# A change to a kernel

A Trainium2 kernel in raw Bass. Each change is traced through the code before it is run; then its result is given, and at the end why.

## The inputs

From the reference program:

~~~python
kernel_name = 'mk_decoder_preln_d1_seqx_r8_6ef2df'
~~~

The reference program's inputs, by name, type and shape:

~~~text
x: float32 [8, 256, 128]
ctx_1024: float32 [8, 1601, 128]
mask_Bx1x1xS2_ff0: float32 [8, 1, 1, 1601]
L0_attn_Wq: float32 [128, 128]
L0_attn_Wk: float32 [128, 128]
L0_attn_Wv: float32 [128, 128]
L0_attn_Wo: float32 [128, 128]
L0_attn_rel_emb: float32 [32, 16]
L0_xattn_cq_w: float32 [128, 128]
L0_xattn_cq_b: float32 [128]
L0_xattn_ck_w: float32 [128, 128]
L0_xattn_ck_b: float32 [128]
L0_xattn_cv_w: float32 [128, 128]
L0_xattn_cv_b: float32 [128]
L0_xattn_co_w: float32 [128, 128]
L0_xattn_co_b: float32 [128]
L0_xattn_co_g: float32 [128]
L0_xattn_co_be: float32 [128]
L0_xattn_sq_w: float32 [128, 128]
L0_xattn_sq_b: float32 [128]
L0_xattn_sk_w: float32 [128, 128]
L0_xattn_sk_b: float32 [128]
L0_xattn_sv_w: float32 [128, 128]
L0_xattn_sv_b: float32 [128]
L0_xattn_so_w: float32 [128, 128]
L0_xattn_so_b: float32 [128]
L0_xattn_so_g: float32 [128]
L0_xattn_so_be: float32 [128]
L0_xattn_fi_w: float32 [128, 512]
L0_xattn_fi_b: float32 [512]
L0_xattn_fo_w: float32 [512, 128]
L0_xattn_fo_b: float32 [128]
L0_xattn_fo_g: float32 [128]
L0_xattn_fo_be: float32 [128]
L0_ffn_w_gate: float32 [128, 8]
L0_ffn_w_gate_up: float32 [8, 128, 1024]
L0_ffn_w_down: float32 [8, 512, 128]
~~~

## The kernel

This version passes the check below. Parts that the changes do not touch are left out, as marked.

~~~python
import numpy as np
import concourse.bass as bass
from concourse import mybir
from contextlib import ExitStack
F32 = mybir.dt.float32
F32R = mybir.dt.float32r
BF16 = mybir.dt.bfloat16
U32 = mybir.dt.uint32
ALU = mybir.AluOpType
ACT = mybir.ActivationFunctionType
AX = mybir.AxisListType
B, S, D = 8, 256, 128
H, HD = 16, 8
NCTX = 1601
TOK = B * S
# ... lines 16 to 18 left out
TERMS_Q = (0, 0, 0, 1, 1, 2)
TERMS_K = (0, 1, 2, 0, 1, 0)
TROWS = 2 * HD
ROW_M, ROW_MASK = TROWS * len(TERMS_Q), TROWS * len(TERMS_Q) + 3
K_RUNS = ((0, 3), (3 * TROWS, 2), (5 * TROWS, 1))
ONES = float(np.array([0x3F803F80], np.uint32).view(np.float32)[0])
SCALE = float(HD) ** -0.5
# ... lines 26 to 28 left out
EPS = 1e-5
# ... lines 30 to 49 left out
class Build:
    def __init__(self, nc, ins, out):
        self.nc, self.ins, self.out = nc, ins, out
        self.stack = ExitStack()
        self.names = 0
        self.sems = []
# ... lines 56 to 58 left out
    def sem(self, name, stack):
        self.names += 1
        if not self.sems:
            stack.callback(self.clear)
        self.sems.append(self.nc.alloc_semaphore(f"{name}_{self.names}"))
        return self.sems[-1]
# ... lines 65 to 67 left out
        self.sems = []
def allocate(k):
    nc = k.nc
    k.X = k.sb("X", [128, NT, D])
    k.Y = k.sb("Y", [128, NT, D])
    k.CAT = k.sb("CAT", [128, TOK])
    k.XT = k.sb("XT", [128, TOK])
    k.WQK = k.sb("WQK", [128, 6, D])
    k.WVO = k.sb("WVO", [128, 6, D])
    k.LATE = k.sb("LATE", [128, 2 * FF + len(ROW) * D])
    k.FI = k.LATE[:, 0:FF]
    k.FO = k.LATE[:, FF:2 * FF].rearrange("p (f n) -> p f n", f=FT)
    k.ROWS = k.LATE[:, 2 * FF:].rearrange("p (r n) -> p r n", r=len(ROW))
    k.COLS = k.sb("COLS", [128, 12])
    k.ID = k.sb("ID", [128, 128])
# ... lines 83 to 85 left out
    k.STAT = k.sb("STAT", [128, NT, 6])
    k.MV = k.sb("MV", [128, NT, 2])
    k.RSTD = k.sb("RSTD", [128, NT])
    k.HALF = k.sb("HALF", [128, NT])
    k.BANK = [k.stack.enter_context(nc.psum_tensor(f"bank{i}", [128, 512], F32)) for i in range(8)]
    k.RING = [bank[:, :] for bank in k.BANK]
    k.PO, k.PX = k.BANK[6], k.BANK[7]
    def dram(name, shape, dt):
        return nc.dram_tensor(name, shape, dt, kind="Internal")
    k.dU = dram("bias_parts", [2, H, NREL], F32)
    k.dQ = [dram(f"q_parts{i}", [3, 2, HD, PAIRS, TOK], BF16) for i in range(3)]
    k.dK = [dram(f"k_parts{i}", [3, 2, HD, PAIRS, TOK], BF16) for i in range(3)]
# ... lines 98 to 100 left out
ROW = {n: i for i, n in enumerate(["cv_b", "co_b", "co_g", "co_be", "sv_b", "so_b", "so_g", "so_be",
                                   "fo_b", "fo_g", "fo_be"])}
COL = {"cq": 0, "ck": 1, "sq": 2, "sk": 3, "fi": 4}
WQ = {"A": 0, "C": 2, "S": 4}
# ... lines 105 to 107 left out
    return bass.AP(tensor=k.ins["fills"].tensor, offset=int(ones) * (TOK // 2),
                   ap=[[0, n] for n in shape] + [[1, TOK // 2]])
def phase_setup(k):
    nc, I = k.nc, k.ins
# ... lines 112 to 213 left out
def phase_norm(k, src, dst, then_transpose=True):
    nc = k.nc
    with ExitStack() as st:
        stats = k.sem("stats", st)
        meanvar = k.sem("meanvar", st)
        eps_added = k.sem("eps_added", st)
        rstd = k.sem("rstd", st)
        normed = k.sem("normed", st)
# ... lines 222 to 225 left out
        def _(v):
            def statistics(g):
                for t in range(4 * g, 4 * g + 4):
                    nc.vector.bn_stats(k.STAT[:, t, :], src[:, t, :]).then_inc(stats, 1)
                for t in range(4 * g, 4 * g + 4):
                    v.wait_ge(stats, t + 1)
                    nc.vector.bn_aggr(k.MV[:, t, :], k.STAT[:, t, :]).then_inc(meanvar, 1)
            def variance(g):
                v.wait_ge(meanvar, 4 * (g + 1))
                nc.vector.tensor_scalar(k.RSTD[:, 4 * g:4 * g + 4], k.MV[:, 4 * g:4 * g + 4, 1], EPS, None,
                                        ALU.add).then_inc(eps_added, 1)
            statistics(0)
            variance(0)
            for g in range(NG):
# ... lines 240 to 242 left out
                v.wait_ge(rstd, g + 1)
                for t in range(4 * g, 4 * g + 4):
                    nc.vector.tensor_scalar(dst[:, t, :], src[:, t, :], k.MV[:, t, 0:1], k.RSTD[:, t:t + 1],
                                            ALU.subtract, ALU.mult).then_inc(normed, 1)
        @block.gpsimd
        def _(pl):
            for g in range(NG):
                four = slice(4 * g, 4 * g + 4)
                pl.wait_ge(eps_added, g + 1)
                nc.gpsimd.tensor_tensor(k.RSTD[:, four], k.RSTD[:, four], k.HALF[:, four], ALU.pow).then_inc(rstd, 1)
        @block.tensor
        def _(pe):
            for g in range(NT // 4):
                pe.wait_ge(normed, 4 * (g + 1))
                for j in range(4):
                    last = nc.tensor.transpose(k.RING[g][:, 128 * j:128 * (j + 1)], dst[:, 4 * g + j, :], k.ID[:, :])
                last.then_inc(turned, 1)
        @block.scalar
        def _(act):
            for g in range(NT // 4):
                act.wait_ge(turned, g + 1)
                nc.scalar.activation(k.XT[:, 512 * g:512 * (g + 1)], k.RING[g], ACT.Copy)
def split_parts(eng, ns, sem, base, parts, x):
    ns.tensor_copy(parts[0], x).then_inc(sem, 1)
    eng.wait_ge(sem, base + 1)
    split_lower(eng, ns, sem, base + 1, parts, x)
def split_lower(eng, ns, sem, base, parts, x):
    ns.tensor_tensor(x, x, parts[0], ALU.subtract).then_inc(sem, 1)
    eng.wait_ge(sem, base + 1)
# ... lines 272 to 287 stand in the diff
    items = [(what, c) for c in range(4) for what in "qk"]
    owner = [int(i in (2, 5)) for i in range(len(items))]
    turn = [owner[:i + 1].count(owner[i]) for i in range(len(items))]
    with ExitStack() as st:
        xf = k.sb("xf", [128, 4, 512], stack=st)
        parts = k.sb("parts", [128, 2, 3, TOK], BF16, stack=st)
        projected = k.sem("projected", st)
# ... lines 295 to 298 left out
        first_stored, first_in = k.sem("first_stored", st), k.sem("first_in", st)
        block = st.enter_context(nc.Block())
        @block.tensor
        def _(pe):
            for i, (what, c) in enumerate(items):
                if i >= 4:
                    pe.wait_ge(copied, i - 3)
                nc.tensor.matmul(k.RING[4 + i % 4], k.WQK[:, wq + (what == "k"), :], k.XT[:, 512 * c:512 * (c + 1)],
                                 start=True, stop=True).then_inc(projected, 1)
# ... lines 308 to 314 left out
        def _(act):
            for i, (what, c) in enumerate(items):
                act.wait_ge(projected, i + 1)
                if i >= 4:
                    act.wait_ge(split[owner[i - 4]], 3 * turn[i - 4])
                bias = (bq if what == "q" else bk)
                for out in (xf[:, i % 4, :], parts[:, int(what == "k"), 0, 512 * c:512 * (c + 1)]):
                    last = nc.scalar.activation(out, k.RING[4 + i % 4], ACT.Identity,
                                                bias=k.COLS[:, bias:bias + 1] if bias is not None else 0.0,
                                                scale=SCALE if what == "q" else 1.0)
# ... lines 325 to 353 left out
        def _(sp):
            made = 0
            if name == "S":
# ... lines 357 to 359 left out
                sp.dma_start(k.KP[ROW_MASK:ROW_MASK + 3, :, :].bitcast(F32), zeros(k, [3, PAIRS])).then_inc(stored, 16)
                made += 1
            for i, (what, c) in enumerate(items):
                sp.wait_ge(split[owner[i]], 3 * turn[i])
                dram = (k.dQ if what == "q" else k.dK)[n].ap().rearrange("a s d p n -> (s d p) a n")
                sp.dma_start(dram[:, :, 512 * c:512 * (c + 1)], parts[:, int(what == "k"), :, 512 * c:512 * (c + 1)]
                             ).then_inc(stored if c else first_stored, 16)
# ... lines 367 to 373 stand in the diff
def batch_of(g):
    return divmod(g, PAIRS)
def head_sums(k, bank, slot_of, b):
    for kind in range(2):
        for parity in range(2):
            for j in range(4):
                last = k.nc.tensor.matmul(bank[32 * j:32 * j + 32, S * kind:S * (kind + 1)], k.SEL[:, kind, parity, :],
# ... lines 381 to 386 stand in the diff
    which = {"A": 0, "S": 2}[name]
    UNITS, PER_BATCH = B * PAIRS // 2, PAIRS // 2
    GRAIN, PM, SCORE = [k.BANK[0], k.BANK[1], k.PX], k.BANK[2], k.BANK[3:6]
    QK_LOADS = 16 * (2 * len(TERMS_Q) + len(K_RUNS))
    NO = 5
# ... lines 392 to 409 left out
    with ExitStack() as st:
# ... lines 411 to 418 left out
        own = k.sb("OT", [128, 2 * S], stack=st)
        PT = [xt[:, i, :] for i in range(4)] + [y[:, i, :] for i in range(4)]
        OT = more + [own[:, :]]
        MG = k.sb("MG", [128, 3, 2, 2, QT], stack=st)
        MN = k.sb("MN", [128, 3, 2, 2, QT], stack=st)
        MP = k.sb("MP", [128, 3, 8, 3], BF16, stack=st)
        REC = k.LATE[:, 8 * S:9 * S] if bias else k.sb("REC", [128, S], stack=st)[:, :]
        ZERO = k.sb("ZERO", [128, 1], stack=st)
        TOUCH = k.sb("TOUCH", [1, 8], stack=st)
        JUNK = k.sb("JUNK", [128, 4, S], BF16, stack=st) if bias else None
        def sem(n):
            return k.sem(n, st)
        grain_made, grain_read, neg_ready, max_split = (sem(n) for n in
# ... lines 432 to 438 stand in the diff
        def ot(g):
            return OT[(g // 2) % NO][:, S * (g % 2):S * (g % 2 + 1)]
        def copy_maxima(copy, eng, u):
            b, p = batch_of(2 * u)
            eng.wait_ge(m_turned, u + 1)
            copy(k.QP[ROW_M:ROW_M + 3, p:p + 2, :, b * S:(b + 1) * S],
# ... lines 445 to 447 left out
        def _(pe):
            def take_bank(what, n):
                if turn[what, n] >= 3:
# ... lines 451 to 453 left out
                    else:
                        pe.wait_ge(sums_done, m + 1)
                return grain_bank(what, n)
            def grain(u, i):
# ... lines 458 to 465 stand in the diff
                                            k.KP[:, p, b * S:(b + 1) * S], start=True, stop=True)
                last.then_inc(grain_made, 1)
            def scores(u, i):
                n, t = 4 * u + i, i % 2
                b, p = batch_of(2 * u + i // 2)
                if bias and b == 0 and t == 0:
# ... lines 472 to 478 left out
                last = nc.tensor.matmul(bank[:, :], k.KP[:, p, a:a + 128], k.QP[:, p, :, b * S:(b + 1) * S],
# ... lines 480 to 485 left out
            def values(u, i):
                pe.wait_ge(exp_done, 4 * u + 4)
                if u == 0:
                    pe.wait_ge(psum_cleared, 1)
# ... lines 490 to 501 left out
            def max_rows(u, i):
# ... lines 503 to 510 left out
            def batch_sums(b, i):
# ... lines 512 to 532 left out
        def _(v):
            nc.vector.memset(k.PO[:, :], 0.0).then_inc(psum_cleared, 1)
            def maxima(u, i):
# ... lines 536 to 556 left out
                else:
                    nc.vector.tensor_reduce(MN[:, u % 3, j, s, :], bank[:, :].rearrange("p (q n) -> p q n", q=QT),
                                            AX.X, ALU.max, negate=True).then_inc(grain_read, 1)
            def negate(u, i):
# ... lines 561 to 563 left out
                nc.vector.tensor_scalar(MN[:, u % 3, :, :, :], MG[:, u % 3, :, :, :], -1.0, None,
                                        ALU.mult).then_inc(neg_ready, 1)
            def divide(b, i):
                bank = grain_bank("c", b)
                v.wait_ge(sums_turned, b + 1)
                if b > 0:
                    v.wait_ge(sums_done, b)
                nc.vector.reciprocal(REC, bank[:, S:2 * S]).then_inc(rec_done, 1)
                v.wait_ge(rec_done, b + 1)
                nc.vector.tensor_tensor(k.CAT[:, b * S:(b + 1) * S], bank[:, 0:S], REC,
                                        ALU.mult).then_inc(sums_done, 1)
# ... lines 575 to 581 left out
        def _(pl):
            nc.gpsimd.memset(ZERO[:, :], 0.0).then_inc(zero_made, 1)
            pl.wait_ge(zero_made, 1)
            def copy(out, x):
                return nc.gpsimd.tensor_tensor(out, x, ZERO[:, :].broadcast_to(list(x.shape)), ALU.add)
            def split_maxima(u, i):
# ... lines 588 to 594 left out
                parts = [MP[:, u % 3, :, a] for a in range(3)]
                copy(parts[0], x).then_inc(max_split, 1)
                pl.wait_ge(max_split, 4 * u + 1)
                nc.gpsimd.tensor_tensor(x, x, parts[0], ALU.subtract).then_inc(max_split, 1)
                pl.wait_ge(max_split, 4 * u + 2)
                copy(parts[1], x).then_inc(max_split, 1)
                pl.wait_ge(max_split, 4 * u + 3)
                nc.gpsimd.tensor_tensor(parts[2], x, parts[1], ALU.subtract).then_inc(max_split, 1)
            run(pool_plan, {"split": split_maxima})
        @block.sync
        def _(sp):
            if bias:
# ... lines 607 to 616 stand in the diff
    what, i = ("T", "T", "K", "K", "V", "V", None, None)[p], 2 * (p % 2)
    rounds = [(what, i, 0), (what, i + 1, 0)] if what else []
    bursts = {tiles[-1]: i for i, tiles in enumerate(V_BURSTS)}
    plan = []
    for j in range(T):
        t = j + LEAD
        plan.append(("s", t % T, t // T))
# ... lines 624 to 642 left out
def cross_steps(actions, plan=cross_plan):
    for step in range(-2, B * PAIRS + 1):
        b, p = divmod(step, PAIRS)
        for what, i, ahead in plan(p):
            if what not in actions:
                continue
            if what in ("T", "K", "V"):
                if 0 <= b < LAST_BATCH:
                    actions[what](b + 1, i)
            elif what == "c":
                if b > 0:
                    actions[what](b - 1, i)
            elif 0 <= step + ahead < B * PAIRS:
                actions[what](step + ahead, i)
# ... lines 657 to 660 left out
def phase_cross(k):
    nc = k.nc
    T, N, G = NTILES, NCTX, 16
    rows = [min(128, N - 128 * t) for t in range(T)]
    CW = (NCTX + 3) // 4
    chunks = [(c * CW, min(CW, N - c * CW)) for c in range(4)]
# ... lines 667 to 669 left out
    NP, NO = 8, 10
    GRAIN, RING = k.BANK[0:4], [k.BANK[4], k.BANK[5], k.PX]
# ... lines 672 to 674 left out
    def bank_of(what, unit, i):
        return RING[turn[what, unit, i] % 3]
    fours = [list(range(t, min(t + 4, T))) for t in range(0, T, 4)]
    LOADS = 16 * (len(K_RUNS) + 1)
    Q_LOADS = 16 * 2 * len(TERMS_Q)
    with ExitStack() as st:
        VP = [k.sb(f"VP{i}", [128, T, H, HD + 1], stack=st) for i in range(2)]
        own = k.sb("PT", [128, NP - 2, 2 * S], stack=st)
        xt = k.XT[:, :].rearrange("p (r n) -> p r n", r=4)
        PT = [own[:, i, :] for i in range(NP - 2)] + [xt[:, 2, :], xt[:, 3, :]]
        KF = xt[:, 0:2, :]
        OT = k.sb("OT", [128, NO, S], stack=st)
        MG = k.sb("MG", [128, 4, 4, 4], stack=st)
        MN = k.sb("MN", [128, 4, 4], stack=st)
        MP = k.sb("MP", [128, 4, 4, 3], BF16, stack=st)
        REC = k.sb("REC", [128, S], stack=st)
        ZERO = k.sb("ZERO", [128, 1], stack=st)
# ... lines 692 to 697 stand in the diff
            return k.sem(n, st)
        m_ready, m_read = sem("m_ready"), sem("m_read")
# ... lines 700 to 712 stand in the diff
        def _(pe):
            def take_bank(what, unit, i):
                n = turn[what, unit, i]
                if n >= 3:
                    old, a, j = TURNS[n - 3]
                    if old == "s":
                        pe.wait_ge(exp_done, T * a + j + 1)
                    elif old == "m":
                        pe.wait_ge(m_rows, a + 1)
                    elif old == "c":
                        pe.wait_ge(sums_done, a + 1)
                    elif old == "T":
                        pe.wait_ge(ctx_t_taken, 4 * a + j + 1)
                    elif old == "K":
                        pe.wait_ge(k_taken, 4 * a + j + 1)
                    else:
                        pe.wait_ge(v_taken, 4 * a + j + 1)
                return RING[n % 3]
            def grain(g, u):
                n = G * g + u
                b, p = batch_of(g)
                s, qt, a, w = grains[u]
                if n >= NG:
                    pe.wait_ge(m_read, n - NG + 1)
# ... lines 737 to 744 stand in the diff
                                 k.KP[:, p, a:a + w], start=True, stop=True).then_inc(m_ready, 1)
            def scores(g, t):
                b, p = batch_of(g)
                if t == 0:
                    pe.wait_ge(m_rows, g + 1)
                bank = take_bank("s", g, t)
                nc.tensor.matmul(bank[0:rows[t], :], k.KP[:, p, 128 * t:128 * t + rows[t]],
                                 k.QP[:, p, :, b * S:(b + 1) * S], start=True, stop=True).then_inc(s_ready, 1)
            def values(g, i):
                b, p = batch_of(g)
                pe.wait_ge(exp_done, T * g + V_BURSTS[i][-1] + 1)
# ... lines 756 to 770 left out
            def max_rows(g, i):
# ... lines 772 to 777 left out
            def batch_sums(b, i):
                pe.wait_ge(o_read, PAIRS * (b + 1))
                head_sums(k, take_bank("c", b, i), lambda g: OT[:, g % NO, :], b).then_inc(sums_turned, 1)
            def turn_context(b, i):
                if i == 0:
                    pe.wait_ge(ctx_in, 32 * (b + 1))
                bank = take_bank("T", b, i)
                for j, t in enumerate(fours[i]):
                    m = rows[t]
                    last = nc.tensor.transpose(bank[:, 128 * j:128 * j + m], CN[0:m, t, :], k.ID[0:m, 0:m])
                last.then_inc(ctx_turned, 1)
            def make_keys(b, i):
                if i == 0:
                    pe.wait_ge(ctx_t_taken, 4 * (b + 1))
                bank = take_bank("K", b, i)
                a, w = chunks[i]
                nc.tensor.matmul(bank[:, 0:w], k.WQK[:, WQ["C"] + 1, :], CT[:, a:a + w],
                                 start=True, stop=True).then_inc(k_made, 1)
            def make_values(b, i):
                bank = take_bank("V", b, i)
                for j, t in enumerate(fours[i]):
                    m = rows[t]
                    last = nc.tensor.matmul(bank[0:m, 128 * j:128 * (j + 1)], CT[:, 128 * t:128 * t + m],
# ... lines 801 to 814 stand in the diff
                n = T * g + t
                act.wait_ge(s_ready, n + 1)
                if n >= NP:
                    old, tile = divmod(n - NP, T)
                    act.wait_ge(pv_done, NV * old + burst_of[tile] + 1)
                nc.scalar.activation(PT[n % NP][0:rows[t], :], bank_of("s", g, t)[0:rows[t], :],
                                     ACT.Exp).then_inc(exp_done, 1)
            def place_maxima(g, i):
                b, p = batch_of(g)
                act.wait_ge(m_turned, g + 1)
                nc.scalar.copy(k.QP[ROW_M:ROW_M + 3, p, :, b * S:(b + 1) * S],
                               bank_of("m", g, i)[:, :].bitcast(BF16)[ROW_M:ROW_M + 3, 0:2 * S]
                               .rearrange("r (s n) -> r s n", s=2)).then_inc(m_rows, 1)
            def read_sums(g, i):
# ... lines 829 to 831 left out
                nc.scalar.copy(OT[:, g % NO, :], k.PO[:, 0:S]).then_inc(o_read, 1)
            def take_turned(b, i):
                act.wait_ge(ctx_turned, 4 * b + i + 1)
                w = min(512, N - 512 * i)
# ... lines 836 to 859 stand in the diff
            nc.vector.memset(k.PO[:, :], 0.0).then_inc(psum_cleared, 1)
            def maxima(g, u):
                n = G * g + u
                s, qt, a, w = grains[u]
# ... lines 864 to 866 left out
                nc.vector.tensor_reduce(MG[:, g % 4, 2 * s + qt, u % 4:u % 4 + 1], GRAIN[n % NG][:, 0:w],
                                        AX.X, ALU.max).then_inc(m_read, 1)
            def negate(g, i):
# ... lines 870 to 872 left out
                nc.vector.tensor_reduce(MN[:, g % 4, :], MG[:, g % 4, :, :], AX.X, ALU.max,
                                        negate=True).then_inc(neg_ready, 1)
            def divide(b, i):
                bank = bank_of("c", b, i)
                v.wait_ge(sums_turned, b + 1)
                nc.vector.reciprocal(REC[:, :], bank[:, S:2 * S]).then_inc(rec_done, 1)
                v.wait_ge(rec_done, b + 1)
                nc.vector.tensor_tensor(k.CAT[:, b * S:(b + 1) * S], bank[:, 0:S], REC[:, :],
                                        ALU.mult).then_inc(sums_done, 1)
            def take_values(b, i):
                bank = bank_of("V", b, i)
# ... lines 884 to 886 left out
                for j, t in enumerate(fours[i]):
                    m = rows[t]
                    last = nc.vector.tensor_tensor(VP[b % 2][0:m, t, :, 0:HD],
                                                   bank[0:m, 128 * j:128 * (j + 1)].rearrange("p (h d) -> p h d", h=H),
# ... lines 891 to 902 stand in the diff
        @block.gpsimd
        def _(pl):
            nc.gpsimd.memset(ZERO[:, :], 0.0).then_inc(zero_made, 1)
            pl.wait_ge(zero_made, 1)
            def copy(out, x):
                return nc.gpsimd.tensor_tensor(out, x, ZERO[:, :].broadcast_to(list(x.shape)), ALU.add)
            def split_maxima(g, i):
# ... lines 910 to 912 left out
                x, parts = MN[:, g % 4, :], [MP[:, g % 4, :, a] for a in range(3)]
                copy(parts[0], x).then_inc(max_split, 1)
                pl.wait_ge(max_split, 4 * g + 1)
                nc.gpsimd.tensor_tensor(x, x, parts[0], ALU.subtract).then_inc(max_split, 1)
                pl.wait_ge(max_split, 4 * g + 2)
                copy(parts[1], x).then_inc(max_split, 1)
                pl.wait_ge(max_split, 4 * g + 3)
                nc.gpsimd.tensor_tensor(parts[2], x, parts[1], ALU.subtract).then_inc(max_split, 1)
            def split_keys(b, i):
                pl.wait_ge(k_taken, 4 * b + i + 1)
                if i == 0:
                    pl.wait_ge(k_stored, 48 * b)
                a, w = chunks[i]
                done = 4 * (4 * (b - 1) + i)
                x, parts = KF[:, i % 2, 0:w], [KPARTS[:, j, a:a + w] for j in range(3)]
                copy(parts[0], x).then_inc(k_split, 1)
                pl.wait_ge(k_split, done + 1)
                nc.gpsimd.tensor_tensor(x, x, parts[0], ALU.subtract).then_inc(k_split, 1)
                pl.wait_ge(k_split, done + 2)
# ... lines 932 to 943 stand in the diff
            ctx = k.ins["ctx"].rearrange("b n d -> (b n) d")
            dC = k.dC.ap().rearrange("b a s d p n -> (b a s d) p n")
            full = NCTX // 128
            per_batch = 3 * TROWS
            def load_context(b):
                sp.dma_start(CN[:, 0:full, :], ctx[bass.ds(b * NCTX, full * 128), :]
                             .rearrange("(t p) d -> p t d", p=128)).then_inc(ctx_in, 16)
                sp.dma_start(CN[0:rows[full], full, :],
# ... lines 952 to 958 stand in the diff
                    sp.dma_start(dC[bass.ds(b * per_batch + TROWS * a, TROWS), :, :].rearrange("r p n -> (r p) n"),
                                 KPARTS[:, a, :]).then_inc(k_stored, 16)
                sp.wait_ge(k_stored, 48 * (b + 1))
            def load_keys(b, p):
                for r, parts in K_RUNS:
                    sp.dma_start(k.KP[r:r + TROWS * parts, p, 0:N],
                                 dC[bass.ds(b * per_batch, TROWS * parts), p, :]).then_inc(kp_in[p], 16)
                sp.dma_start(k.KP[ROW_MASK:ROW_MASK + 3, p, 0:N],
                             k.dMask.ap()[:, bass.ds(b * NCTX, NCTX)]).then_inc(kp_in[p], 16)
            def store_queries(c):
                sp.dma_start(k.dQ[1].ap().rearrange("a s d p n -> (s d p) a n")[:, :, 512 * c:512 * (c + 1)],
                             QPARTS[:, :, 512 * c:512 * (c + 1)]).then_inc(q_stored, 16)
# ... lines 971 to 994 stand in the diff
                    load_keys(b + 1, p)
def phase_output(k, o_weight, o_bias, residual, gain, beta, ffn=False, late=False):
    nc = k.nc
    with ExitStack() as st:
        GE = k.sb("GE", [128, 2, FT, 512], stack=st) if ffn else None
        HS = k.sb("HS", [128, NT, D], stack=st)
        ca_turned, ca_taken = k.sem("ca_turned", st), k.sem("ca_taken", st)
        projected, added, biased = k.sem("projected", st), k.sem("added", st), k.sem("biased", st)
        stats, meanvar, eps_added, rstd = (k.sem(n, st) for n in ("stats", "meanvar", "eps_added", "rstd"))
        scaled, done, turned = (k.sem(n, st) for n in ("scaled", "done", "turned"))
        NG = NT // 4
        first_in, zero_made, first_split = (k.sem(n, st) for n in ("first_in", "zero_made", "first_split"))
        block = st.enter_context(nc.Block())
        if ffn:
            @block.sync
            def _(sp):
                for e in range(2):
                    load_expert(k, sp, e, e, first_in)
                sp.dma_start(k.WG[:, :], k.ins["w_gate"]).then_inc(first_in, 16)
                sp.dma_start(k.IOTA[:, :], k.ins["iota"]).then_inc(first_in, 16)
                sp.wait_ge(first_in, 96)
        if late:
            @block.sync
            def _(sp):
                sp.dma_start(k.FI, k.ins["fi_w"]).then_inc(first_in, 16)
                sp.dma_start(k.FO, k.ins["fo_w"].rearrange("(f p) n -> p f n", p=128)).then_inc(first_in, 16)
                sp.dma_start(k.ROWS, k.ins["row_vectors"].unsqueeze(0).broadcast_to([128, len(ROW), D])
                             ).then_inc(first_in, 16)
                sp.wait_ge(first_in, 48)
        @block.tensor
        def _(pe):
# ... lines 1026 to 1032 left out
            def project(g):
                if g >= 2:
                    pe.wait_ge(added, g - 1)
# ... lines 1036 to 1060 left out
        def _(act):
            for g in range(NG if ffn else 0):
                if g >= 2:
                    act.wait_ge(projected, g - 1)
                for f in range(FT):
                    i = FT * g + f
                    act.wait_ge(ca_turned, i + 1)
                    nc.scalar.activation(GE[:, g % 2, f, :], k.RING[i % 4], ACT.Gelu,
                                         bias=k.COLS[:, COL["fi"] + f:COL["fi"] + f + 1]).then_inc(ca_taken, 1)
# ... lines 1070 to 1074 left out
        def _(v):
            def join(g):
                four = slice(4 * g, 4 * g + 4)
# ... lines 1078 to 1092 left out
            def normalise(g):
                for t in range(4 * g, 4 * g + 4):
                    nc.vector.scalar_tensor_tensor(out=HS[:, t, :], in0=HS[:, t, :], scalar=k.MV[:, t, 0:1],
                                                   in1=k.ROWS[:, gain, :], op0=ALU.subtract,
                                                   op1=ALU.mult).then_inc(scaled, 1)
                v.wait_ge(rstd, g + 1)
                for t in range(4 * g, 4 * g + 4):
                    v.wait_ge(scaled, t + 1)
                    last = nc.vector.scalar_tensor_tensor(out=k.Y[:, t, :], in0=HS[:, t, :], scalar=k.RSTD[:, t:t + 1],
                                                          in1=k.ROWS[:, beta, :], op0=ALU.mult, op1=ALU.add)
                last.then_inc(done, 1)
# ... lines 1104 to 1113 left out
        def _(pl):
# ... lines 1115 to 1118 left out
            for g in range(NG):
                four = slice(4 * g, 4 * g + 4)
# ... lines 1121 to 1123 left out
            for g in range(NG):
                four = slice(4 * g, 4 * g + 4)
# ... lines 1126 to 1146 left out
    for j, (w, parts, n) in enumerate(((k.WU, k.WUP, 2 * FF), (k.WD, k.WDP, FF))):
# ... lines 1148 to 1152 left out
def phase_experts(k):
# ... lines 1154 to 1156 left out
    with ExitStack() as st:
# ... lines 1158 to 1180 left out
        scaled, summed, sum_turned, added, out_done = (k.sem(n, st) for n in
# ... lines 1182 to 1297 left out
        def _(v):
# ... lines 1299 to 1353 left out
            def scale(e, slot, c):
# ... lines 1355 to 1358 left out
                nc.vector.tensor_tensor(TMP[:, c % 2, :], k.RING[4 + c % 2], GATE[:, slot, 512 * c:512 * (c + 1)],
                                        ALU.mult).then_inc(scaled, 1)
            chunk_steps(v, activations, scale)
            for c in range(CH):
                four = slice(4 * c, 4 * c + 4)
                v.wait_ge(sum_turned, c + 1)
                nc.vector.tensor_tensor(k.X[:, four, :], k.X[:, four, :],
                                        k.RING[c].rearrange("p (t d) -> p t d", t=4), ALU.add).then_inc(added, 1)
        @block.gpsimd
        def _(pl):
# ... lines 1369 to 1372 left out
            def accumulate(e, c):
                pl.wait_ge(scaled, e * CH + (c + 1 + Z))
                pl.wait_ge(summed, e * CH + (c - 3 + Z))
                nc.gpsimd.tensor_tensor(SUM[:, 512 * c:512 * (c + 1)], SUM[:, 512 * c:512 * (c + 1)], TMP[:, c % 2, :],
                                        ALU.add).then_inc(summed, 1)
# ... lines 1378 to 1389 left out
def program(nc, ins, out):
    k = Build(nc, ins, out)
    with k.stack:
        allocate(k)
        with ExitStack() as st:
            k.KP = k.sb("KP", [128, PAIRS, TOK], BF16, stack=st)
            k.QP = k.sb("QP", [128, PAIRS, 2, TOK], BF16, stack=st)
            phase_setup(k)
            phase_norm(k, k.X, k.Y)
            with ExitStack() as own:
                k.VPS = k.sb("VPS", [128, NT, H, HD + 1], stack=own)
# ... lines 1401 to 1408 stand in the diff
                k.VPS = k.sb("VPS", [128, NT, H, HD + 1], stack=own)
                phase_projections(k, "S", 8 + COL["sq"], COL["sk"], ROW["sv_b"])
                phase_self(k, "S")
            phase_output(k, 5, ROW["so_b"], k.Y, ROW["so_g"], ROW["so_be"])
        allocate_experts(k, k.stack)
        phase_output(k, None, ROW["fo_b"], k.Y, ROW["fo_g"], ROW["fo_be"], ffn=True)
        phase_norm(k, k.X, k.Y)
        phase_experts(k)
def constants():
    hot = one_hot_positions()
    eye = np.eye(128, dtype=np.float32)
    return {"constants": np.concatenate([eye, eye[::-1], head_selector()], axis=1),
            "hot": hot[:, ::-1], "fills": np.stack([np.full(TOK // 2, v, np.float32) for v in (0.0, ONES)]),
            "iota": np.ascontiguousarray(np.broadcast_to(np.arange(E, dtype=np.float32), (128, E)))}
# ... lines 1423 to 1434 left out
def kernel(**inputs):
# ... lines 1436 to 1441 left out
    arrays, ins = {}, {}
    for name, a in data.items():
        arrays[f"in_{name}"] = a
        ins[name] = nc.dram_tensor(f"in_{name}", a.shape, _mybir.dt.from_np(a.dtype), kind="ExternalInput").ap()
# ... lines 1446 to 1449 left out
~~~

## The check

Each version is built for the chip and then run in the instruction-level simulator with its race detector on. The run must end, and the outputs must be finite and agree with the reference within bounds. A version can fail by a data race, a semaphore race, a deadlock, NaN or inf, wrong values, a read of memory that it has not written, or a refusal by the build. The simulator fills memory that was never written with NaN and refuses most reads of bytes that still belong to an earlier tile. The race detector takes semaphore waits and drains, with what follows from them, as order. Queue order serves between TensorE's matmuls and transposes, except in the row-tile case below; on another engine it does not order a compute instruction's write after an earlier compute instruction's read, whatever the distance. It also counts as data races, when nothing orders them, two engines on one PSUM bank and 32-partition quadrant, reads included; two matmuls from different row tiles of one tiling mode into one bank and quadrant; and two Pool instructions in which different Q7 cores both read or both write the same 16 partitions, the cores being counted from each operand's start partition. A wait on an engine's compute instruction covers its earlier compute instructions. Most reads of SBUF or PSUM bytes last written under another tensor's name are refused, padding included.

## Change 1, to the kernel above

~~~diff
--- before.py
+++ after.py
@@ -272,16 +272,16 @@
     ns.tensor_copy(parts[1], x).then_inc(sem, 1)
     eng.wait_ge(sem, base + 2)
     ns.tensor_tensor(parts[2], x, parts[1], ALU.subtract).then_inc(sem, 1)
-def load_batch(k, sp, n, b, keys, sem):
-    dQ, dK = (d[n].ap().rearrange("a s d p n -> (a s d) p n") for d in (k.dQ, k.dK))
-    tokens = bass.ds(b * S, S)
-    if keys:
-        for r, parts in K_RUNS:
-            sp.dma_start(k.KP[r:r + TROWS * parts, :, tokens], dK[0:TROWS * parts, :, tokens]).then_inc(sem, 16)
+def load_queries(k, sp, n, c, sem):
+    dQ, tokens = k.dQ[n].ap().rearrange("a s d p n -> (a s d) p n"), slice(512 * c, 512 * (c + 1))
     for t, part in enumerate(TERMS_Q):
         for s in range(2):
             r, src = TROWS * t + HD * s, TROWS * part + HD * s
             sp.dma_start(k.QP[r:r + HD, :, s, tokens], dQ[src:src + HD, :, tokens]).then_inc(sem, 16)
+def load_keys(k, sp, n, c, sem):
+    dK, tokens = k.dK[n].ap().rearrange("a s d p n -> (a s d) p n"), slice(512 * c, 512 * (c + 1))
+    for r, parts in K_RUNS:
+        sp.dma_start(k.KP[r:r + TROWS * parts, :, tokens], dK[0:TROWS * parts, :, tokens]).then_inc(sem, 16)
 def phase_projections(k, name, bq, bk, bv):
     nc = k.nc
     wq, n = WQ[name], {"A": 0, "S": 2}[name]
@@ -367,7 +367,8 @@
                 made += c > 0
                 if i == 1:
                     sp.wait_ge(first_stored, 32)
-                    load_batch(k, sp, n, 0, True, first_in)
+                    load_keys(k, sp, n, 0, first_in)
+                    load_queries(k, sp, n, 0, first_in)
             sp.wait_ge(stored, 16 * made)
             sp.wait_ge(first_in, 16 * (len(K_RUNS) + 2 * len(TERMS_Q)))
 NTILES = CTX_TILES
@@ -381,6 +382,23 @@
                                           slot_of(PAIRS * b + 2 * j + parity), start=(parity == 0), stop=(parity == 1),
                                           skip_group_check=True)
     return last
+def join_and_measure(k, v, g, out, projected, other, sems):
+    added, stats, meanvar, eps_added = sems
+    nc, four = k.nc, slice(4 * g, 4 * g + 4)
+    nc.vector.tensor_tensor(out[:, four, :], projected.rearrange("p (t d) -> p t d", t=4), other[:, four, :],
+                            ALU.add).then_inc(added, 1)
+    v.wait_ge(added, g + 1)
+    for t in range(4 * g, 4 * g + 4):
+        nc.vector.bn_stats(k.STAT[:, t, :], out[:, t, :]).then_inc(stats, 1)
+    for t in range(4 * g, 4 * g + 4):
+        v.wait_ge(stats, t + 1)
+        nc.vector.bn_aggr(k.MV[:, t, :], k.STAT[:, t, :]).then_inc(meanvar, 1)
+    v.wait_ge(meanvar, 4 * (g + 1))
+    nc.vector.tensor_scalar(k.RSTD[:, four], k.MV[:, four, 1], EPS, None, ALU.add).then_inc(eps_added, 1)
+def root(k, pl, g, eps_added, rstd):
+    four = slice(4 * g, 4 * g + 4)
+    pl.wait_ge(eps_added, g + 1)
+    k.nc.gpsimd.tensor_tensor(k.RSTD[:, four], k.RSTD[:, four], k.HALF[:, four], ALU.pow).then_inc(rstd, 1)
 def phase_self(k, name):
     nc = k.nc
     bias = name == "A"
@@ -432,7 +450,8 @@
                                                         ("grain_made", "grain_read", "neg_ready", "max_split"))
         m_turned, m_rows, s_ready, exp_done = sem("m_turned"), sem("m_rows"), sem("s_ready"), sem("exp_done")
         pv_done, o_read, sums_turned = sem("pv_done"), sem("o_read"), sem("sums_turned")
-        rec_done, sums_done, qk_in = sem("rec_done"), sem("sums_done"), sem("qk_in")
+        rec_done, sums_done = sem("rec_done"), sem("sums_done")
+        qk_in = [sem(f"qk_in{c}") for c in range(4)]
         psum_cleared, zero_made = sem("psum_cleared"), sem("zero_made")
         bias_in = [sem(f"bias_in{p}") for p in range(PAIRS)] if bias else None
         block = st.enter_context(nc.Block())
@@ -458,8 +477,8 @@
                 n = 4 * u + i
                 b, p = batch_of(2 * u + i // 2)
                 bank = take_bank("g", n)
-                if b > 0 and p == 0 and i == 0:
-                    pe.wait_ge(qk_in, QK_LOADS * b)
+                if b > 0 and b % 2 == 0 and p == 0 and i == 0:
+                    pe.wait_ge(qk_in[b // 2], QK_LOADS)
                 for qt in range(QT):
                     last = nc.tensor.matmul(bank[:, S * qt:S * (qt + 1)],
                                             k.QP[:, p, i % 2, b * S + 128 * qt:b * S + 128 * (qt + 1)],
@@ -607,10 +626,9 @@
                 for h in range(H):
                     src = bass.AP(tensor=k.dU.ap().tensor, offset=h * NREL, ap=[[1, 128], [H * NREL, 2], [1, BW]])
                     sp.dma_start(k.U[:, :, h, :], src).then_inc(bias_in[h // 2], 16)
-            for b in range(1, B):
-                if b > 1:
-                    sp.wait_ge(qk_in, QK_LOADS * (b - 1))
-                load_batch(k, sp, which, b, True, qk_in)
+            for c in range(1, 4):
+                load_keys(k, sp, which, c, qk_in[c])
+                load_queries(k, sp, which, c, qk_in[c])
 V_BURSTS = (range(0, 4), range(4, 8), range(8, NTILES))
 def cross_plan(p):
     T, G, LEAD = NTILES, 16, 3
@@ -692,6 +710,7 @@
         CN = k.sb("CN", [128, T, D], stack=st)
         CT = k.sb("CT", [128, T * 128], stack=st)
         KPARTS = k.sb("KPARTS", [128, 3, N], BF16, stack=st)
+        KF0 = OT[:, 0:4, :].rearrange("p (c j) n -> p c (j n)", c=2)
         QF = k.CAT[:, :].rearrange("p (c n) -> p c n", c=4)
         QPARTS = own[:, :, :].bitcast(BF16).rearrange("p r n -> p (r n)").rearrange("p (a n) -> p a n", a=3)
         def sem(n):
@@ -700,13 +719,17 @@
         neg_ready, max_split, m_turned, m_rows = sem("neg_ready"), sem("max_split"), sem("m_turned"), sem("m_rows")
         s_ready, exp_done, pv_done = sem("s_ready"), sem("exp_done"), sem("pv_done")
         o_read, sums_turned, rec_done, sums_done = sem("o_read"), sem("sums_turned"), sem("rec_done"), sem("sums_done")
-        qk_in, vp_set, zero_made, psum_cleared = sem("qk_in"), sem("vp_set"), sem("zero_made"), sem("psum_cleared")
+        qk_in = [sem(f"qk_in{c}") for c in range(4)]
+        vp_set, zero_made, psum_cleared = sem("vp_set"), sem("zero_made"), sem("psum_cleared")
         ctx_in, ctx_turned, ctx_t_taken = sem("ctx_in"), sem("ctx_turned"), sem("ctx_t_taken")
         k_made, k_taken, k_split, k_stored = sem("k_made"), sem("k_taken"), sem("k_split"), sem("k_stored")
         v_made, v_taken = sem("v_made"), sem("v_taken")
         k_first, q_made, q_taken, q_stored = sem("k_first"), sem("q_made"), sem("q_taken"), sem("q_stored")
         q_split = [sem("q_split_first"), sem("q_split_rest")]
-        maxima_zero = sem("maxima_zero")
+        maxima_zero, late_in = sem("maxima_zero"), sem("late_in")
+        k_rest, projected, added, stats, meanvar = (sem(n) for n in ("k_rest", "projected", "added", "stats", "meanvar"))
+        eps_added, rstd, normed, y_turned, x_taken = (sem(n) for n in
+                                                      ("eps_added", "rstd", "normed", "y_turned", "x_taken"))
         kp_in = [sem(f"kp_in{p}") for p in range(PAIRS)]
         block = st.enter_context(nc.Block())
         @block.tensor
@@ -737,8 +760,8 @@
                 if n == 0:
                     pe.wait_ge(maxima_zero, 16)
                     pe.wait_ge(q_taken, 4)
-                if p == 0 and u == 0:
-                    pe.wait_ge(qk_in, Q_LOADS * (b + 1))
+                if p == 0 and u == 0 and b % 2 == 0:
+                    pe.wait_ge(qk_in[b // 2], Q_LOADS)
                 if u == 0:
                     pe.wait_ge(kp_in[p], LOADS * (b + 1))
                 nc.tensor.matmul(GRAIN[n % NG][:, 0:w], k.QP[:, p, s, b * S + 128 * qt:b * S + 128 * (qt + 1)],
@@ -801,14 +824,46 @@
                                             k.WVO[:, WQ["C"], :], start=True, stop=True)
                 last.then_inc(v_made, 1)
             prepare = {"T": turn_context, "K": make_keys, "V": make_values}
-            for c in range(4):
-                nc.tensor.matmul(k.RING[c], k.WQK[:, WQ["C"], :], k.XT[:, 512 * c:512 * (c + 1)],
+            def project_self(g):
+                for j in range(4):
+                    t = 4 * g + j
+                    last = nc.tensor.matmul(GRAIN[g][:, 128 * j:128 * (j + 1)], k.CAT[:, 128 * t:128 * (t + 1)],
+                                            k.WVO[:, 1, :], start=True, stop=True)
+                last.then_inc(projected, 1)
+            def turn_normed(g):
+                pe.wait_ge(added, g + 1)
+                pe.wait_ge(normed, 4 * (g + 1))
+                for j in range(4):
+                    last = nc.tensor.transpose(GRAIN[g][:, 128 * j:128 * (j + 1)], k.Y[:, 4 * g + j, :], k.ID[:, :])
+                last.then_inc(y_turned, 1)
+            def make_queries(g):
+                pe.wait_ge(x_taken, g + 1)
+                nc.tensor.matmul(GRAIN[g][:, :], k.WQK[:, WQ["C"], :], k.XT[:, 512 * g:512 * (g + 1)],
                                  start=True, stop=True).then_inc(q_made, 1)
             pe.wait_ge(psum_cleared, 1)
-            for what in "TKV":
-                for i in range(4):
-                    prepare[what](0, i)
-            cross_steps({"s": scores, "g": grain, "v": values, "m": max_rows, "c": batch_sums, **prepare})
+            project_self(0)
+            project_self(1)
+            turn_context(0, 0)
+            turn_context(0, 1)
+            project_self(2)
+            project_self(3)
+            turn_context(0, 2)
+            turn_context(0, 3)
+            turn_normed(0)
+            make_keys(0, 0)
+            make_queries(0)
+            make_keys(0, 1)
+            turn_normed(1)
+            make_keys(0, 2)
+            make_queries(1)
+            make_keys(0, 3)
+            for g in range(2, 4):
+                turn_normed(g)
+                make_queries(g)
+            for i in range(4):
+                make_values(0, i)
+            cross_steps({"s": scores, "g": grain, "v": values, "m": max_rows, "c": batch_sums,
+                         "T": turn_context, "K": make_keys, "V": make_values})
         @block.scalar
         def _(act):
             def exponentials(g, t):
@@ -836,24 +891,45 @@
                 nc.scalar.copy(CT[:, 512 * i:512 * i + w], bank_of("T", b, i)[:, 0:w]).then_inc(ctx_t_taken, 1)
             def take_keys(b, i):
                 act.wait_ge(k_made, 4 * b + i + 1)
-                if b == 0 and i >= 2:
-                    act.wait_ge(k_first, 4 * (i - 1))
-                elif b == 1 and i < 2:
-                    act.wait_ge(k_first, 16)
-                elif b > 0:
+                if b > 1 or i >= 2 and b == 1:
                     act.wait_ge(k_split, 4 * (4 * (b - 1) + i - 1))
                 a, w = chunks[i]
                 nc.scalar.activation(KF[:, i % 2, 0:w], bank_of("K", b, i)[:, 0:w], ACT.Identity,
                                      bias=k.COLS[:, COL["ck"]:COL["ck"] + 1]).then_inc(k_taken, 1)
-            for c in range(4):
-                act.wait_ge(q_made, c + 1)
-                nc.scalar.activation(QF[:, c, :], k.RING[c], ACT.Identity, scale=SCALE,
-                                     bias=k.COLS[:, 8 + COL["cq"]:9 + COL["cq"]]).then_inc(q_taken, 1)
+            def take_first_keys(i):
+                act.wait_ge(k_made, i + 1)
+                if i >= 2:
+                    act.wait_ge(k_first, 3 * (i - 1))
+                a, w = chunks[i]
+                for out in (KF0[:, i % 2, 0:w], KPARTS[:, 0, a:a + w]):
+                    last = nc.scalar.activation(out, bank_of("K", 0, i)[:, 0:w], ACT.Identity,
+                                                bias=k.COLS[:, COL["ck"]:COL["ck"] + 1])
+                last.then_inc(k_taken, 1)
+            def take_normed(g):
+                act.wait_ge(y_turned, g + 1)
+                nc.scalar.copy(k.XT[:, 512 * g:512 * (g + 1)], GRAIN[g][:, :]).then_inc(x_taken, 1)
+            def take_queries(g):
+                act.wait_ge(q_made, g + 1)
+                for out in (QF[:, g, :], QPARTS[:, 0, 512 * g:512 * (g + 1)]):
+                    last = nc.scalar.activation(out, GRAIN[g][:, :], ACT.Identity, scale=SCALE,
+                                                bias=k.COLS[:, 8 + COL["cq"]:9 + COL["cq"]])
+                last.then_inc(q_taken, 1)
             for i in range(4):
                 take_turned(0, i)
-            for i in range(4):
-                take_keys(0, i)
+            take_normed(0)
+            take_first_keys(0)
+            take_queries(0)
+            take_first_keys(1)
+            take_normed(1)
+            take_queries(1)
+            take_first_keys(2)
+            take_first_keys(3)
+            for g in range(2, 4):
+                take_normed(g)
+                take_queries(g)
             act.wait_ge(q_stored, 16 * 4)
+            act.wait_ge(k_first, 6)
+            act.wait_ge(k_rest, 6)
             cross_steps({"s": exponentials, "m": place_maxima, "o": read_sums, "T": take_turned, "K": take_keys})
         @block.vector
         def _(v):
@@ -891,12 +967,36 @@
                                                    k.ROWS[0:m, ROW["cv_b"], :].rearrange("p (h d) -> p h d", h=H),
                                                    ALU.add)
                 last.then_inc(v_taken, 1)
-            v.wait_ge(q_taken, 1)
-            split_parts(v, nc.vector, q_split[0], 0, [QPARTS[:, a, 0:512] for a in range(3)], QF[:, 0, :])
-            for i, (a, w) in enumerate(chunks):
+            def measure(g):
+                v.wait_ge(projected, g + 1)
+                join_and_measure(k, v, g, k.X, GRAIN[g][:, :], k.X, (added, stats, meanvar, eps_added))
+            def normalise(g):
+                v.wait_ge(rstd, g + 1)
+                for t in range(4 * g, 4 * g + 4):
+                    nc.vector.tensor_scalar(k.Y[:, t, :], k.X[:, t, :], k.MV[:, t, 0:1], k.RSTD[:, t:t + 1],
+                                            ALU.subtract, ALU.mult).then_inc(normed, 1)
+            def split_queries(g):
+                v.wait_ge(q_taken, g + 1)
+                split_lower(v, nc.vector, q_split[0], 3 * g,
+                            [QPARTS[:, a, 512 * g:512 * (g + 1)] for a in range(3)], QF[:, g, :])
+            def split_first_keys(i):
+                a, w = chunks[i]
                 v.wait_ge(k_taken, i + 1)
-                split_parts(v, nc.vector, k_first, 4 * i, [KPARTS[:, j, a:a + w] for j in range(3)], KF[:, i % 2, 0:w])
+                split_lower(v, nc.vector, k_first, 3 * i, [KPARTS[:, j, a:a + w] for j in range(3)], KF0[:, i % 2, 0:w])
+            measure(0)
+            measure(1)
+            normalise(0)
+            measure(2)
+            normalise(1)
+            split_queries(0)
+            split_first_keys(0)
+            measure(3)
+            split_first_keys(1)
+            normalise(2)
+            split_queries(1)
+            normalise(3)
             v.wait_ge(vp_set, 2)
+            v.wait_ge(late_in, 48)
             for i in range(4):
                 take_values(0, i)
             cross_steps({"g": maxima, "neg": negate, "c": divide, "V": take_values}, vector_plan)
@@ -932,12 +1032,25 @@
                 copy(parts[1], x).then_inc(k_split, 1)
                 pl.wait_ge(k_split, done + 3)
                 nc.gpsimd.tensor_tensor(parts[2], x, parts[1], ALU.subtract).then_inc(k_split, 1)
-            for c in range(1, 4):
-                pl.wait_ge(q_taken, c + 1)
-                split_parts(pl, nc.gpsimd, q_split[1], 4 * (c - 1),
-                            [QPARTS[:, a, 512 * c:512 * (c + 1)] for a in range(3)], QF[:, c, :])
-                if c < 3:
-                    nc.gpsimd.memset(VP[c - 1][:, :, :, :], 1.0).then_inc(vp_set, 1)
+            def split_first_keys(i):
+                a, w = chunks[i]
+                pl.wait_ge(k_taken, i + 1)
+                split_lower(pl, nc.gpsimd, k_rest, 3 * (i - 2), [KPARTS[:, j, a:a + w] for j in range(3)],
+                            KF0[:, i % 2, 0:w])
+            def split_queries(g):
+                pl.wait_ge(q_taken, g + 1)
+                split_lower(pl, nc.gpsimd, q_split[1], 3 * (g - 2),
+                            [QPARTS[:, a, 512 * g:512 * (g + 1)] for a in range(3)], QF[:, g, :])
+            root(k, pl, 0, eps_added, rstd)
+            root(k, pl, 1, eps_added, rstd)
+            nc.gpsimd.memset(VP[0][:, :, :, :], 1.0).then_inc(vp_set, 1)
+            root(k, pl, 2, eps_added, rstd)
+            nc.gpsimd.memset(VP[1][:, :, :, :], 1.0).then_inc(vp_set, 1)
+            split_first_keys(2)
+            root(k, pl, 3, eps_added, rstd)
+            split_first_keys(3)
+            split_queries(2)
+            split_queries(3)
             cross_steps({"split": split_maxima, "K": split_keys})
         @block.sync
         def _(sp):
@@ -952,7 +1065,8 @@
                              ctx[bass.ds(b * NCTX + full * 128, rows[full]), :]).then_inc(ctx_in, 16)
             def store_parts(b):
                 if b == 0:
-                    sp.wait_ge(k_first, 16)
+                    sp.wait_ge(k_first, 6)
+                    sp.wait_ge(k_rest, 6)
                 else:
                     sp.wait_ge(k_split, 16 * b)
                 for a in range(3):
@@ -971,24 +1085,32 @@
             load_context(0)
             sp.dma_start(k.QP[ROW_M:ROW_M + 3, :, :, :].rearrange("r p s n -> r (p s) n").bitcast(F32),
                          zeros(k, [3, 2 * PAIRS])).then_inc(maxima_zero, 16)
-            sp.wait_ge(q_split[0], 4)
+            sp.dma_start(k.ROWS, k.ins["row_vectors"].unsqueeze(0).broadcast_to([128, len(ROW), D])).then_inc(late_in, 16)
+            sp.dma_start(k.FI, k.ins["fi_w"]).then_inc(late_in, 16)
+            sp.dma_start(k.FO, k.ins["fo_w"].rearrange("(f p) n -> p f n", p=128)).then_inc(late_in, 16)
+            sp.wait_ge(q_split[0], 3)
             store_queries(0)
+            sp.wait_ge(ctx_turned, 4)
+            load_context(1)
             sp.wait_ge(q_stored, 16)
-            load_batch(k, sp, 1, 0, False, qk_in)
+            load_queries(k, sp, 1, 0, qk_in[0])
             store_parts(0)
             for p in range(3):
                 load_keys(0, p)
-            for c in range(1, 4):
-                sp.wait_ge(q_split[1], 4 * c)
+            sp.wait_ge(q_split[0], 6)
+            store_queries(1)
+            for c in range(2, 4):
+                sp.wait_ge(q_split[1], 3 * (c - 1))
                 store_queries(c)
             for p in range(3, PAIRS):
                 load_keys(0, p)
             sp.wait_ge(q_stored, 16 * 4)
+            for c in range(1, 4):
+                load_queries(k, sp, 1, c, qk_in[c])
             for b in range(LAST_BATCH):
-                sp.wait_ge(ctx_turned, 4 * (b + 1))
-                load_context(b + 1)
-                sp.wait_ge(qk_in, Q_LOADS * (b + 1))
-                load_batch(k, sp, 1, b + 1, False, qk_in)
+                sp.wait_ge(ctx_turned, 4 * (b + 2))
+                if b + 2 < B:
+                    load_context(b + 2)
                 store_parts(b + 1)
                 for p in range(PAIRS):
                     sp.wait_ge(s_ready, T * (PAIRS * b + p + 1))
@@ -1401,8 +1523,6 @@
                 phase_projections(k, "A", None, None, None)
                 k.U = k.sb("U", [128, 2, H, BW], stack=own)
                 phase_self(k, "A")
-            phase_output(k, 1, None, k.X, None, None, late=True)
-            phase_norm(k, k.X, k.Y)
             phase_cross(k)
             phase_output(k, 3, ROW["co_b"], k.Y, ROW["co_g"], ROW["co_be"])
             with ExitStack() as own:
~~~

### Trace

1. Hunks in the diff's order.
 - `load_batch` splits into `load_queries` and `load_keys`, each over 512 tokens.
 - `phase_projections` calls both for chunk 0 on `first_in`.
 - New helpers `join_and_measure` and `root`.
 - `phase_self`: `qk_in` becomes four semaphores, the PE waits on even batches, and SP issues chunks 1 to 3 with no pacing.
 - `phase_cross`: `KF0` over `OT[:, 0:4, :]`; new semaphores.
 - PE, ACT, Vector, Pool and SP take over the self-attention output projection, residual, norm and transpose, with queries and first keys interleaved. Banks 0 to 3 are `GRAIN`.
 - SP loads `ROWS`, `FI`, `FO` on `late_in`; context is loaded one batch earlier.
 - `program` drops `phase_output(k, 1, ...)` and `phase_norm`.

2. Load counts. `TERMS_Q` has 6 entries and `K_RUNS` 3, so `load_queries` issues 12 DMAs (192) and `load_keys` 3 (48). `first_in` is awaited at 16*(3+12)=240: equal. `QK_LOADS` is 240 and `Q_LOADS` 192, matching each `qk_in[c]`. In the projections, chunk 0 is loaded after `first_stored` 32, which needs both chunk-0 stores, q and k.

3. Does `phase_self` read a chunk early? Batches 0 and 1 lie in chunk 0, loaded before the phase. At b=2 the PE waits `qk_in[1]` at 240; b=3 shares that chunk; b=6 waits `qk_in[3]`. The wait stands on the batch's first grain, ahead of its scores in the PE queue. The early DMAs write other token columns than those being read, in rows 0 to 95, while `copy_maxima` data sits at `ROW_M`=96. No overlap.

4. `split_lower` increments three times: subtract, copy, subtract. So `k_first` ends at 6 (Vector, chunks 0 and 1), `k_rest` at 6 (Pool, chunks 2 and 3), `q_split[0]` at 6 and `q_split[1]` at 6. Bases are 3*i, 3*(i-2), 3*g, 3*(g-2). SP waits 3, then 6 and 3*(c-1)=3, 6. All agree.

5. Does a ring bank change owner order? The PE order is T0 T1 T2 T3, K0 to K3, V0 to V3, with other work between that uses only `GRAIN`. The old order was T, K, V as well, so the `turn` numbers keep their sequence. The lines building `TURNS` are left out. K3 (n=7) waits `k_taken` 1 and V0 (n=8) waits `k_taken` 2; both are reachable.

6. `GRAIN[g]` in turn: `project_self(g)` writes; `v.wait_ge(projected, g + 1)` guards the Vector read; `turn_normed` waits `added` g+1 before writing; ACT reads after `y_turned`; `make_queries` waits `x_taken`; ACT reads twice after `q_made`; the first grain waits `q_taken` 4. No bank meets two engines at once, which the Trainium skill's page on PSUM names as a collision.

7. `QF` lies over `k.CAT`, which `project_self` reads. Can `take_queries(g)` overwrite CAT too soon? It waits `q_made` g+1, issued on the PE after `project_self(g)`, and a wait covers earlier instructions of that engine. Closed for each g, since block g covers exactly CAT columns 512g to 512g+511.

8. `KF0`: [128, 4, 256] becomes [128, 2, 512]; chunk widths are 401, 401, 401, 398, so they fit. Chunk 2 reuses slot 0 after `k_first` 3, chunk 3 slot 1 after 6. ACT's later `OT` writes come after `k_first` 6 and `k_rest` 6, hence after every reader.

9. With the `b == 1, i < 2` wait gone, `take_keys` writes `KF`, which is XT columns 0 to 1023. Who read them last? `make_queries(0)` and `(1)`; ACT itself waited `q_made` 2 earlier. For b=1, i=2 the wait is `k_split` 4; for b=2, i=0 it is 12, when chunk 2 of b=1 is split. PT's XT rows 2 and 3 are covered by `q_made` 3 and 4. `QPARTS`, over `own`, is freed by ACT's `q_stored` 64.

10. Norm chain. The X add waits on `added`; `stats` is waited t+1 and `meanvar` 4(g+1); `eps_added` precedes `root`, and `rstd` precedes `normalise`. `stats` reaches 16. The columns of `RSTD`, `MV` and `STAT` are disjoint per group. The add has one PSUM input, legal for Vector; Pool touches SBUF only.

11. Cycle hunt.
 - Vector reaches `normalise(0)` after measures 0 and 1, which need `projected` 2; the PE gives that before any context wait. `split_queries(0)` needs `q_taken` 1, given by N0, take_normed(0), Q0, all supplied.
 - ACT's chunk 2 needs `k_first` 3, which Vector gives before `measure(3)`. Chunk 3 needs 6: Vector's chunk 1 needs `k_taken` 2, which ACT gave earlier.
 - Pool's chunk 2 needs `k_taken` 3 before `root(3)`; ACT reaches it after Q1, which needs only `normalise(1)`. N2 needs `normed` 12 through `root(2)`, which stands before Pool's chunk 2. N3 needs `root(3)`, after it. The chain ends.

12. SP chain: `q_split[0]` 3, `ctx_turned` 4, `q_stored` 16, then `k_first` and `k_rest` 6. None depends on a later SP instruction, since ACT's `q_stored` 64 wait comes after all its producers. Only one query store is out when 16 is awaited, so its increments cannot be mixed.

13. Context: `load_context(1)` overwrites `CN` after `ctx_turned` 4, when all four turns of batch 0 have read it. The PE has then passed `ctx_in` 32, so batch 1's increments cannot satisfy it. In the loop, b=0 waits 8 and loads batch 2. If `LAST_BATCH` is B-1 (its line is unprinted), b=6 waits 32 and loads nothing. The turns of b+1 come during batch b, whose keys were queued in the iteration before, so the wait is met.

14. Removed phases: `ROWS` is read by `take_values` after `late_in` 48, from three DMAs. `FI` and `FO` are covered by that wait for later phases. X, Y and XT are all rewritten before their reads. CAT and `WVO[:, 1, :]` match the dropped call with weight 1. Its bias and gain were None, so X then normalised Y is the same arithmetic as printed; its full body is left out. `HALF` was already used by the first `phase_norm`.

15. No SBUF tile is added. DRAM: `load_queries` for chunks 1 to 3 follows `q_stored` 64, after all stores. PE waits `qk_in[b // 2]` on even batches.

16. Weighing: no fault was found. The riskiest new access is `take_queries` writing `QF` over CAT, closed by `act.wait_ge(q_made, g + 1)`; next comes `OT` lent to `KF0`, closed by ACT's `k_first` and `k_rest` waits. The forecast is a pass, with residual doubt in the unprinted `TURNS` and output lines.

Verdict before the run: it passes the check (chance of passing: 85 in 100).

### Result

The version passed the check. It also gave the right result on a Trainium2 chip.

## Why change 1 passed

A near version failed with a semaphore race:

~~~text
SemaphoreRace: PE (I-843) waits for semaphore $113 qk_in_79 >= 240, which can be met by SP (I-3870) (incremented it to 16), SP (I-3871) (incremented it to 32), SP (I-3872) (incremented it to 48), SP (I-3873) (incremented it to 64), SP (I-3874) (incremented it to 80), SP (I-3875) (incremented it to 96), SP (I-3876) (incremented it to 112), SP (I-3877) (incremented it to 128), SP (I-3878) (incremented it to 144), SP (I-3879) (incremented it to 160), SP (I-3880) (incremented it to 176), SP (I-3881) (incremented it to 192), SP (I-3882) (incremented it to 208), SP (I-3883) (incremented it to 224), SP (I-3884) (incremented it to 240) and also by SP (I-3900) (incremented it to 496), SP (I-3901) (in [cut]
~~~

From that version to this one:

~~~diff
--- before.py
+++ after.py
@@ -451,5 +451,6 @@
         m_turned, m_rows, s_ready, exp_done = sem("m_turned"), sem("m_rows"), sem("s_ready"), sem("exp_done")
         pv_done, o_read, sums_turned = sem("pv_done"), sem("o_read"), sem("sums_turned")
-        rec_done, sums_done, qk_in = sem("rec_done"), sem("sums_done"), sem("qk_in")
+        rec_done, sums_done = sem("rec_done"), sem("sums_done")
+        qk_in = [sem(f"qk_in{c}") for c in range(4)]
         psum_cleared, zero_made = sem("psum_cleared"), sem("zero_made")
         bias_in = [sem(f"bias_in{p}") for p in range(PAIRS)] if bias else None
@@ -478,5 +479,5 @@
                 bank = take_bank("g", n)
                 if b > 0 and b % 2 == 0 and p == 0 and i == 0:
-                    pe.wait_ge(qk_in, QK_LOADS * (b // 2))
+                    pe.wait_ge(qk_in[b // 2], QK_LOADS)
                 for qt in range(QT):
                     last = nc.tensor.matmul(bank[:, S * qt:S * (qt + 1)],
@@ -627,6 +628,6 @@
                     sp.dma_start(k.U[:, :, h, :], src).then_inc(bias_in[h // 2], 16)
             for c in range(1, 4):
-                load_keys(k, sp, which, c, qk_in)
-                load_queries(k, sp, which, c, qk_in)
+                load_keys(k, sp, which, c, qk_in[c])
+                load_queries(k, sp, which, c, qk_in[c])
 V_BURSTS = (range(0, 4), range(4, 8), range(8, NTILES))
 def cross_plan(p):
@@ -719,5 +720,6 @@
         s_ready, exp_done, pv_done = sem("s_ready"), sem("exp_done"), sem("pv_done")
         o_read, sums_turned, rec_done, sums_done = sem("o_read"), sem("sums_turned"), sem("rec_done"), sem("sums_done")
-        qk_in, vp_set, zero_made, psum_cleared = sem("qk_in"), sem("vp_set"), sem("zero_made"), sem("psum_cleared")
+        qk_in = [sem(f"qk_in{c}") for c in range(4)]
+        vp_set, zero_made, psum_cleared = sem("vp_set"), sem("zero_made"), sem("psum_cleared")
         ctx_in, ctx_turned, ctx_t_taken = sem("ctx_in"), sem("ctx_turned"), sem("ctx_t_taken")
         k_made, k_taken, k_split, k_stored = sem("k_made"), sem("k_taken"), sem("k_split"), sem("k_stored")
@@ -760,5 +762,5 @@
                     pe.wait_ge(q_taken, 4)
                 if p == 0 and u == 0 and b % 2 == 0:
-                    pe.wait_ge(qk_in, Q_LOADS * (b // 2 + 1))
+                    pe.wait_ge(qk_in[b // 2], Q_LOADS)
                 if u == 0:
                     pe.wait_ge(kp_in[p], LOADS * (b + 1))
@@ -1092,5 +1094,5 @@
             load_context(1)
             sp.wait_ge(q_stored, 16)
-            load_queries(k, sp, 1, 0, qk_in)
+            load_queries(k, sp, 1, 0, qk_in[0])
             store_parts(0)
             for p in range(3):
@@ -1105,5 +1107,5 @@
             sp.wait_ge(q_stored, 16 * 4)
             for c in range(1, 4):
-                load_queries(k, sp, 1, c, qk_in)
+                load_queries(k, sp, 1, c, qk_in[c])
             for b in range(LAST_BATCH):
                 sp.wait_ge(ctx_turned, 4 * (b + 2))
~~~

The place most easily broken is the load loop in `phase_self`. The change drops the paced loop and its `sp.wait_ge(qk_in, QK_LOADS * (b - 1))`, so 45 DMAs for chunks 1 to 3 are issued with no wait between chunks.

The near version let them all increment one `qk_in`. Its first PE wait was for 240, `QK_LOADS` times 1. The message lists I-3870 to I-3884, 15 DMAs bringing the count to 240, "and also by" I-3900 at 496, which is 480 + 16 and so likely chunk 3's first load. Later loads could thus complete the count while part of chunk 1 was still missing.

Here `qk_in = [sem(f"qk_in{c}") for c in range(4)]` gives each chunk its own semaphore. `pe.wait_ge(qk_in[b // 2], QK_LOADS)` can be met only by that chunk's 15 DMAs: 15 × 16 = 240, all of them needed.

The deciding rule is in the message. The Trainium skill's DMA page supports it: DMAs on one queue need not complete in order, and one semaphore is advised per in-flight slot. That page makes stale reads possible on a chip for the near version; no run of it there is shown. `phase_cross` shared one semaphore in the same way and is split too; no failure of its own is shown.

The trace in hindsight. The forecast was right. Step 3 decided most, by pairing each chunk's wait with its own 240. It left unsaid that with the pacing dropped a partial-count wait on one shared `qk_in` could be filled by a later chunk's loads, which the separate semaphores prevent, and step 16 ranked `QF` over CAT as the riskiest access instead. Steps 12 and 13 made the mixing argument only for `q_stored` and `ctx_in`.

Step 14 is false in "X, Y and XT are all rewritten before their reads": `join_and_measure(k, v, g, k.X, GRAIN[g][:, :], k.X, ...)` reads the old X as residual, then writes the sum over it. Step 10's "The X add waits on `added`" is also wrong as worded: the add follows the wait on `projected` and raises `added`, and it is `bn_stats` that waits on `added`.

Steps 5, 13 and 14 rested partly on left-out lines: the building of `TURNS`, the value of `LAST_BATCH`, the old output phase's body. The pass and the chip's right result settle those doubts for this version.

To carry over. When a change removes the wait that paced groups of DMAs, check whether a partial-count wait on their shared semaphore can be filled by a later group; a semaphore per group, awaited at its full count, closes that.
